# A change to a kernel

A Trainium2 kernel in raw Bass. Each change is traced through the code before it is run; then its result is given, and at the end why.

## The inputs

The reference program's inputs, by name, type and shape:

~~~text
x: float32 [32, 512, 64, 64]
L0_conv_conv1_w: float32 [128, 512]
L0_conv_bn1_g: float32 [128]
L0_conv_bn1_b: float32 [128]
L0_conv_bn1_m: float32 [128]
L0_conv_bn1_v: float32 [128]
L0_conv_q_w: float32 [64, 128]
L0_conv_bnq_g: float32 [64]
L0_conv_bnq_b: float32 [64]
L0_conv_bnq_m: float32 [64]
L0_conv_bnq_v: float32 [64]
L0_conv_k_w: float32 [16, 128]
L0_conv_v_w: float32 [32, 128]
L0_conv_bnv_g: float32 [32]
L0_conv_bnv_b: float32 [32]
L0_conv_bnv_m: float32 [32]
L0_conv_bnv_v: float32 [32]
L0_conv_emb: float32 [16, 15, 15]
L0_conv_bn2_g: float32 [128]
L0_conv_bn2_b: float32 [128]
L0_conv_bn2_m: float32 [128]
L0_conv_bn2_v: float32 [128]
L0_conv_conv3_w: float32 [512, 128]
L0_conv_bn3_g: float32 [512]
L0_conv_bn3_b: float32 [512]
L0_conv_bn3_m: float32 [512]
L0_conv_bn3_v: float32 [512]
~~~

## The kernel

This version passes the check below. Parts that the changes do not touch are left out, as marked.

~~~python
from contextlib import ExitStack
import concourse.bass as bass
from concourse.bass import OrderedEngineSet
from concourse import mybir
F32 = mybir.dt.float32
BF16 = mybir.dt.bfloat16
ALU = mybir.AluOpType
ACT = mybir.ActivationFunctionType
AX_X = mybir.AxisListType.X
P = 128
EPS = 1e-5
GROUPS = 32
R = 15
PAD = (R - 1) // 2
CHUNK = 1024
HALF = 512
NPART = 3
SPLIT = [(0, 0), (0, 1), (0, 2), (1, 0), (1, 1), (2, 0)]
NG = len(SPLIT)
BLK = 8
WROWS = 21
WCOLS = 22
TROWS = 6 * WROWS
UNITS = 6
TILE_OF = [0, 1, 2, 1, 2, 3]
HALF_OF = [0, 0, 0, 1, 1, 1]
VSLOT = [0, 1, 2, 0]
NS = 8
GUARD = 8
BY_DVE = {0: (5, 7), 1: (1, 3, 5), 2: (1, 3), 3: (3,), 4: (3,), 5: (1, 3, 5, 7)}
ACT_SLOTS = [(u, s) for u in range(UNITS) for s in range(NS) if s not in BY_DVE[u]]
DVE_SLOTS = [(u, s) for u in range(UNITS) for s in range(NS) if s in BY_DVE[u]]
STATS_AT = {1: (0, 0, 0, 0, 2, 2, 2, 2), 2: (1, 1, 1, 2, 1, 1, 2, 1), 3: (2, 2, 2, 2, 2, 2, 2, 0)}
VEC_TILES = [0, 2, 3, 6, 9, 12, 15]
POOL_TILES = [n for n in range(16) if n not in VEC_TILES]
NVEC, NPOOL = len(VEC_TILES), len(POOL_TILES)
HEAD = 1
def front_only():
    return ["gm", "gv", "c0", "nb", "c1", "q0", "k0", "c2", "q1", "k1", "c3", "q2", "k2", "q3", "k3", "cl", "cp"]
def lead_names():
    return [f"w0.{s}" for s in range(NS)] + ["r0", "r1"]
def mix_names():
    order = ["c0", "nb", "c1", "q0", "k0", "o0.0", "o0.1", "c2", "q1", "k1", "o0.2", "o0.3", "c3", "q2", "k2", "q3", "k3",
             "o1.0", "o1.1", "o1.2", "o1.3", "cl", "o2.0", "cp", "o2.1", "o2.2", "o2.3"]
    lead = lead_names()
    for t in range(4):
        order += [f"o3.{t}", lead[t]]
    return order + lead[4:]
def lam_names():
    return [f"w{u}.{s}" for u in range(1, UNITS) for s in range(NS)]
def placed(order, first=0):
    out, n = {}, first
    for name in order:
        if name[0] == "w":
            out[name] = int(name[3:]) % 2
        elif name[0] == "r":
            out[name] = int(name[1])
        elif name in ("gm", "gv"):
            out[name] = 1
        elif name.startswith("o3"):
            out[name] = 2 + int(name[3:]) % 2
        elif name == "cp":
            out[name] = out["cl"]
        else:
            out[name] = n % 4
            n += 1
    return out
def lambda_block(nc, x, w1, bn1, wq, bnq, wk, wv, bnv, emb, bn2, w3, bn3, out):
    B, C, H, W = x.shape
    N = H * W
    CT = C // P
    MID = w1.shape[0]
    QC = wq.shape[0]
    DK = wk.shape[0]
    DV = wv.shape[0]
    HEADS = QC // DK
    KV = DV + DK
    NCH = N // CHUNK
    NXB = W // BLK
    NYB = H // BLK
    XM = 10
    WPAD = W + 2 * PAD
    PT = N // P
    CPG = C // GROUPS
    KG = DK * NG
    ROW = NYB * DV
    PIX = BLK * BLK
    assert MID == P and HEADS * DV == P and DV == 32 and NCH == 4 and CT == 4 and HEADS == 4 and PIX == 64
    xv = x.rearrange("b (c p) h w -> b p c (h w)", p=P)
    ov = out.rearrange("b (c p) h w -> b p c (h w)", p=P)
    ctx = ExitStack()
    with ctx:
        def sb(name, shape, dt=F32):
            return ctx.enter_context(nc.sbuf_tensor(name, shape, dt))
        def sem(name):
            return ctx.enter_context(nc.semaphore(name))
        X = sb("X", [P, NCH, CT, CHUNK])
        region = sb("region", [P, 2 * 8192])
        Qt = sb("Qt", [P, HEADS * N], BF16)
        V = sb("V", [P, 3, NXB, ROW])
        S = sb("S", [P, HEADS, HALF])
# ... lines 102 to 110 left out
        E14 = sb("E14", [KG, 36], BF16)
        kS = sb("kS", [P, PT, DK])
        vbias = sb("vbias", [P, DV])
        st = sb("st", [P, CT, 2 * NCH, 6])
# ... lines 115 to 127 left out
        bcur = sb("bcur", [P, CT])
# ... lines 129 to 134 left out
        qD = nc.dram_tensor("q_parts", (QC, NPART, N), BF16, kind="Internal").ap()
        vD = nc.dram_tensor("v_windows", (WPAD, WROWS, ROW), F32, kind="Internal").ap()
        hD = nc.dram_tensor("lambda_sums", (2, NCH, DV, HEADS, HALF), F32, kind="Internal").ap()
        vR = nc.dram_tensor("v_rest", (WPAD, ROW), F32, kind="Internal").ap()
        Q = Qt[0:KG, :].rearrange("p (hc n b) -> p hc n b", hc=HEADS * NCH, n=PIX)
        Qg = Qt[0:KG, :].rearrange("p (h c n b) -> p h c n b", h=HEADS, c=NCH, n=PIX)
        low = Qt[96:96 + WCOLS, :].bitcast(F32)
        Vrem = low[:, 0:NXB * ROW].rearrange("p (xb r) -> p xb r", xb=NXB)
        Wrem = low[:, 2048:4096].rearrange("p (u h b n) -> p u h b n", u=2, h=HEADS, b=64)
        rep = low[0:DK, 4096:4096 + KG]
        clS = low[0:DK, 4096 + KG:4096 + KG + DV]
        Wt = region[:, :].rearrange("p (u h b n) -> p u h b n", u=2, h=HEADS, b=64)
        vS = region[:, 0:PT * DV].rearrange("p (n c) -> p n c", c=DV)
        o1 = 8192
        h1 = region[:, o1:o1 + 2048].rearrange("p (u n) -> p u n", u=2)
        T = [S[:, 0:2, :].rearrange("p h n -> p (h n)"), S[:, 2:4, :].rearrange("p h n -> p (h n)"), h1[:, 0, :], h1[:, 1, :]]
        q0 = region[0:QC, o1 + 2048:o1 + 4096].bitcast(BF16)
        q12 = region[QC:2 * QC, o1 + 2048:o1 + 6144].bitcast(BF16).rearrange("p (a n) -> p a n", a=2)
        vX = region[0:W, o1 + 4096:o1 + 4096 + BLK * XM * DV].rearrange("p (r m v) -> p r m v", r=BLK, m=XM)
        r1 = region[QC:2 * QC, o1 + 6144:o1 + 8192].rearrange("p (u n) -> p u n", u=2)
        o = 0
        w1r = region[:, o:o + C]; o += C
# ... lines 157 to 160 left out
        ident = region[:, o:o + P]; o += P
        rep0 = region[0:DK, o:o + KG].rearrange("k (a g) -> k a g", g=NG); o += KG
        six = region[0:DK, o:o + 2 * NG].rearrange("k (i g) -> k i g", g=NG); o += 2 * NG
        RR = R * R
        emb6 = region[0:KG, o:o + RR]; o += RR
# ... lines 166 to 168 left out
        ring = [ctx.enter_context(nc.psum_tensor(f"ring{i}", [P, CHUNK], F32)) for i in range(4)]
        def bank_of(k):
            return ring[2 + k // 2][:, (k % 2) * HALF:(k % 2 + 1) * HALF]
        setup_in = sem("setup_in")
        setup_mask = sem("setup_mask")
# ... lines 174 to 224 left out
        half_sum = sem("half_sum")
        half_relu = sem("half_relu")
        pool_out = sem("pool_out")
        dve_link = sem("dve_link")
        x_in = [sem(f"x_in{j}") for j in range(NCH)]
        res_in = [sem(f"res_in{j}") for j in range(NCH)]
        out_done = [sem(f"out_done{j}") for j in range(NCH)]
        q_out = [sem(f"q_out{j}") for j in range(NCH)]
        q_in = [sem(f"q_in{j}") for j in range(NCH)]
        v_out = sem("v_out")
        v_in = [sem(f"v_in{t}") for t in range(4)]
# ... lines 236 to 238 left out
        PRO = front_only() + lead_names()
        LAM = lam_names()[:-4] + ["gm"] + lam_names()[-4:-2] + ["gv"] + lam_names()[-2:]
        LAM_END = lam_names()
        MIX = mix_names()
        END = [f"o{n // 4}.{n % 4}" for n in range(16)]
        AT_PRO = placed(PRO)
        AT_MIX = placed(MIX)
        AT_LAM = placed(LAM)
        AT_LAM_END = placed(LAM_END)
        AT_END = {name: n % 4 for n, name in enumerate(END)}
        def moved(name, im):
            if name[0] == "w":
                at = (int(name[1]), int(name[3:]))
                if at in ACT_SLOTS:
                    return [(w_by_act, im * len(ACT_SLOTS) + ACT_SLOTS.index(at) + 1)]
                return [(w_by_dve, im * len(DVE_SLOTS) + DVE_SLOTS.index(at) + 1)]
            if name == "acc2":
                return [(sum_by_act, im * 4 + 3), (sum_by_dve, im * 4 + 3)]
            if name == "acc3":
                return [(sum_by_act, im * 4 + 4), (sum_by_dve, im * 4 + 4)]
            if name[0] == "o":
                n = int(name[1]) * CT + int(name[3:])
                if n in POOL_TILES:
                    return [(half_sum, im * NPOOL + HEAD + POOL_TILES.index(n) + 1)]
                return [(out_ready, im * NVEC + HEAD + VEC_TILES.index(n) + 1)]
            if name in ("gm", "gv", "nb", "r0", "r1", "cl", "cp"):
                s = {"gm": gmean_ready, "gv": gvar_ready, "nb": nb1_ready, "r0": rem_by_act, "r1": rem_by_dve,
                     "cl": cl_ready, "cp": clp_ready}[name]
                return [(s, im + 1)]
            return [({"c": h1_ready, "q": r1_ready, "k": vs_ready}[name[0]], im * NCH + int(name[1]) + 1)]
        def prior(order, at, before):
            holds, out = dict(before), {}
            for name in order:
                out[name] = holds.get(at[name])
                holds[at[name]] = name
            return out
        LAST_LEAD = {0: "r0", 1: "r1"}
        BEFORE_PRO = prior(PRO, AT_PRO, {})
        BEFORE_LAM = prior(LAM, AT_LAM, LAST_LEAD)
        BEFORE_LAM_END = prior(LAM_END, AT_LAM_END, LAST_LEAD)
        BEFORE_MIX = prior(MIX, AT_MIX, {0: "w5.6", 1: "w5.7", 2: "acc2", 3: "acc3"})
        BEFORE_END = prior(END, AT_END, {0: "w5.6", 1: "w5.7", 2: "acc2", 3: "acc3"})
        def image_of(name, b):
            if name[0] in "oa" or (name[0] == "w" and name[1] != "0"):
                return b
            return b + 1
        def image_lam(name, b):
            return b + 1 if name in ("gm", "gv") else b
        block = ctx.enter_context(nc.Block())
        @block.sync
        def _(sp):
            def load_x(im, j):
                sp.dma_start(X[:, j, :, :], xv[im, :, :, j * CHUNK:(j + 1) * CHUNK]).then_inc(x_in[j], 16)
            def reload(b, j):
                sp.dma_start(X[:, j, :, :], xv[b, :, :, j * CHUNK:(j + 1) * CHUNK]).then_inc(res_in[j], 16)
            def store_q(im, j):
                sp.wait_ge(qparts_ready, im * NCH + j + 1)
                cols = slice(j * CHUNK, (j + 1) * CHUNK)
                sp.dma_start(qD[:, 0, cols], q0[:, cols]).then_inc(q_out[j], 16)
                sp.dma_start(qD[:, 1:NPART, cols], q12[:, :, cols]).then_inc(q_out[j], 16)
            def load_q(im, j):
                sp.wait_ge(q_out[j], im * 32 + 32)
                for g, (a, _e) in enumerate(SPLIT):
                    dst = bass.AP(Qt, g * (HEADS * N) + j * CHUNK, [[NG * HEADS * N, DK], [N, HEADS], [1, CHUNK]])
                    sp.dma_start(dst, qD[:, a, j * CHUNK:(j + 1) * CHUNK].rearrange("(h k) n -> k h n", k=DK))\
                        .then_inc(q_in[j], 16)
            def store_v(im):
                sp.wait_ge(vpad_ready, im * 3 + 3)
                sp.wait_ge(vx_ready, im * (3 * NCH) + 3 * NCH)
                for a, n in ((0, 8), (8, 8), (16, 5)):
                    sp.dma_start(vD[PAD:PAD + W, a:a + n, :],
                                 vX[:, 0:n, a // BLK:a // BLK + NYB, :].rearrange("x r m v -> x r (m v)"))\
                        .then_inc(v_out, 16)
                sp.dma_start(vR[PAD:PAD + W, :], vX[:, 5, 2:2 + NYB, :].rearrange("x m v -> x (m v)"))\
                    .then_inc(v_out, 16)
            def load_v(im):
                sp.wait_ge(v_out, im * 64 + 64)
                for t in range(3):
                    src = bass.AP(vD.tensor, t * TROWS * ROW, [[ROW, P], [BLK * WROWS * ROW, NXB], [1, ROW]])
                    sp.dma_start(V[:, t, :, :], src).then_inc(v_in[t], 16)
                sp.dma_start(Vrem, bass.AP(vR.tensor, 0, [[ROW, WCOLS], [BLK * ROW, NXB], [1, ROW]])).then_inc(vrem_in, 16)
            def load_v3(b):
                sp.wait_ge(first_done, b + 1)
                for p0, n, col in ((0, 84, 18), (84, 42, 4)):
                    src = bass.AP(vD.tensor, col * WROWS * ROW, [[ROW, n], [BLK * WROWS * ROW, NXB], [1, ROW]])
                    sp.dma_start(V[p0:p0 + n, 0, :, :], src).then_inc(v_in[3], 16)
            def shuffle(b, i):
                sp.wait_ge(sum_by_act, b * 4 + 2 * i + 2)
                sp.wait_ge(sum_by_dve, b * 4 + 2 * i + 2)
                sp.dma_start(hD[i].rearrange("c v h n -> (c v) (h n)"), S[:, :, :].rearrange("p h n -> p (h n)"))\
                    .then_inc(h_out[i], 16)
                sp.wait_ge(h_out[i], b * 16 + 16)
                for h in range(HEADS):
                    sp.dma_start(h2[h * DV:(h + 1) * DV, :, i, :], hD[i, :, :, h, :].rearrange("c v n -> v c n"))\
                        .then_inc(h_in[i], 16)
            def store_out(b, n):
                j, t = divmod(n, CT)
                if n in POOL_TILES:
                    sp.wait_ge(pool_out, b * NPOOL + HEAD + POOL_TILES.index(n) + 1)
                else:
                    sp.wait_ge(out_ready, b * NVEC + HEAD + VEC_TILES.index(n) + 1)
                sp.dma_start(ov[b, :, t, j * CHUNK:(j + 1) * CHUNK], X[:, j, t, :]).then_inc(out_done[j], 16)
            for j in range(NCH):
                sp.sem_inc(out_done[j], HEAD)
# ... lines 343 to 348 left out
            emb_at = o - 2 * 128 - 2 * RR
            for g in range(NG):
                dst = bass.AP(region, g * 16384 + emb_at, [[NG * 16384, DK], [1, RR]])
                sp.dma_start(dst, emb.rearrange("k a b -> k (a b)")).then_inc(setup_in, 16)
            sp.wait_ge(setup_pool, 1)
            for n, (bn, size) in enumerate([(bn1, MID), (bn2, P), (bnq, QC), (bnv, DV)]):
                for a in range(4):
                    sp.dma_start(par[0:size, a, n:n + 1],
# ... lines 357 to 367 left out
                    n = min(BLK, WROWS - a)
                    sp.dma_start(vD[x0:x0 + PAD, a:a + n, :],
                                 vX[0:PAD, 0:n, 0:NYB, :].rearrange("x r m v -> x r (m v)")).then_inc(setup_vd, 16)
                sp.dma_start(vR[x0:x0 + PAD, :], vX[0:PAD, 0, 0:NYB, :].rearrange("x m v -> x (m v)"))\
                    .then_inc(setup_vd, 16)
            sp.wait_ge(setup_vd, 8 * 16)
            for j in range(NCH):
                store_q(0, j)
                load_q(0, j)
            store_v(0)
            load_v(0)
            def lam(b, last):
                if not last:
                    for j in range(NCH):
                        sp.wait_ge(out_done[j], b * (16 * CT) + HEAD)
                        load_x(b + 1, j)
                load_v3(b)
                shuffle(b, 0)
                shuffle(b, 1)
            with nc.Fori(0, B - 1, engines=OrderedEngineSet([sp.engine]), hint_back_edge=True,
                         head_slot={sp.engine: 0}) as b:
                lam(b, False)
                store_q(b + 1, 0)
                load_q(b + 1, 0)
                store_out(b, 0)
                store_out(b, 1)
                store_q(b + 1, 1)
                load_q(b + 1, 1)
                store_out(b, 2)
                store_q(b + 1, 2)
                store_out(b, 3)
                store_q(b + 1, 3)
                load_q(b + 1, 2)
                load_q(b + 1, 3)
                store_v(b + 1)
                for n in range(4, 8):
                    store_out(b, n)
                load_v(b + 1)
                for n in range(8, 16):
                    store_out(b, n)
            e = B - 1
            for j in range(NCH):
                sp.wait_ge(out_done[j], e * (16 * CT) + HEAD)
                reload(e, j)
            lam(e, True)
            for n in range(16):
                store_out(e, n)
            for j in range(NCH):
                sp.wait_ge(out_done[j], B * 16 * CT + HEAD)
        N_SETUP_IN = 16 * (5 + NG + 16 + 4 * CT)
        @block.tensor
        def _(pe):
            def take(at, before, name, image, b):
                last = before[name]
                if last is not None:
                    for s, value in moved(last, image(last, b)):
                        pe.wait_ge(s, value)
                return ring[at[name]]
            def taps(u, xo, yo):
                v = int(yo == BLK - 1)
                if TILE_OF[u] == 3:
                    return E3[:, v, xo - 4, GUARD - yo:GUARD - yo + TROWS]
                e0 = GUARD + (6 * TILE_OF[u] - xo + 3) * WROWS - yo
                return Ep[:, v, e0:e0 + TROWS]
            def weights(dst, u, s):
                for i in range(4):
                    pix = 4 * s + i
                    xo, yo = 4 * HALF_OF[u] + pix // BLK, pix % BLK
                    last = nc.tensor.matmul(dst[0:TROWS, i * 256:(i + 1) * 256], taps(u, xo, yo),
                                            Q[:, :, xo * BLK + yo, :], start=(i % 2 == 0), stop=True,
                                            skip_group_check=True)
                last.then_inc(w_full, 1)
            def weights_rest(dst, half):
                for i in range(4):
                    xo = 4 * half + i
                    last = nc.tensor.matmul(dst[96:96 + WCOLS, i * 256:(i + 1) * 256], E14[:, 7 - xo:7 - xo + WCOLS],
                                            Q[:, :, xo * BLK + BLK - 1, :], start=(i % 2 == 0), stop=True,
                                            skip_group_check=True)
                last.then_inc(rem_full, 1)
            def front(name, dst, im):
                kind, j = name[0], int(name[1])
                if kind == "c":
                    for hh in range(2):
                        for c in range(CT):
                            last = nc.tensor.matmul(dst[:, hh * HALF:(hh + 1) * HALF], w1e[:, c, :],
                                                    X[:, j, c, hh * HALF:(hh + 1) * HALF],
                                                    start=(c == 0), stop=(c == CT - 1))
                    last.then_inc(c_full, 1)
                elif kind == "q":
                    pe.wait_ge(h1_ready, im * NCH + j + 1)
                    for hh in range(2):
                        last = nc.tensor.matmul(dst[0:QC, hh * HALF:(hh + 1) * HALF], wqT[:, :],
                                                h1[:, j % 2, hh * HALF:(hh + 1) * HALF], start=True, stop=True)
                    last.then_inc(q_full, 1)
                else:
                    for i in range(CHUNK // P):
                        last = nc.tensor.matmul(dst[:, i * KV:(i + 1) * KV], h1[:, j % 2, i * P:(i + 1) * P],
                                                wkvT[:, :], start=True, stop=True)
                    last.then_inc(k_full, 1)
            def small(name, dst, im):
# ... lines 468 to 471 left out
                elif name == "nb":
# ... lines 473 to 475 left out
                    last.then_inc(nb_full, 1)
                elif name == "cl":
                    for i in range(PT):
                        last = nc.tensor.matmul(dst[96:96 + DK, 0:DV], kS[:, i, :], vS[:, i, :],
                                                start=(i == 0), stop=(i == PT - 1))
                    last.then_inc(cl_full, 1)
# ... lines 482 to 484 left out
            def wait_for(name, im):
# ... lines 486 to 489 left out
                elif name == "c0":
                    pe.wait_ge(w1e_ready, im + 1)
                    for i in range(NCH):
                        pe.wait_ge(x_in[i], im * 16 + 16)
                elif name == "cl":
                    pe.wait_ge(soft_ready, im * NCH + NCH)
                elif name == "cp":
                    pe.wait_ge(cl_ready, im + 1)
                elif name == "w0.0":
                    for j in range(NCH):
                        pe.wait_ge(q_in[j], im * (16 * NG) + 16 * NG)
            def conv3(name, dst):
                j, t = int(name[1]), int(name[3:])
                for yb in range(2):
                    src = h2[:, j, :, yb * 256:(yb + 1) * 256].rearrange("p u (s n) -> p s u n", n=4)
                    last = nc.tensor.matmul(dst[:, yb * HALF:(yb + 1) * HALF], w3T[:, t, :], src, start=True, stop=True)
                last.then_inc(o_full, 1)
            def step(at, before, name, image, b):
# ... lines 508 to 514 left out
                elif name[0] == "w":
                    weights(dst, int(name[1]), int(name[3:]))
                elif name in ("r0", "r1"):
                    weights_rest(dst, int(name[1]))
                elif name in ("gm", "gv", "nb", "cl", "cp"):
                    small(name, dst, im)
                else:
                    front(name, dst, im)
            def content(half):
                for k in range(4):
                    for c in range(NCH):
                        nc.tensor.matmul(bank_of(k)[c * DV:(c + 1) * DV, :]
                                         .rearrange("p (b h n) -> p h n b", b=4, h=HEADS), CLp[:, :],
                                         Qg[:, :, c, half * 32:half * 32 + 32, 4 * k:4 * k + 4],
                                         start=True, stop=False, skip_group_check=True)
            def rest(half, i):
                for g in range(4 * i, 4 * i + 4):
                    for c in range(NCH):
                        dst = bank_of(g // 4)[c * DV:(c + 1) * DV, (g % 4) * P:(g % 4 + 1) * P]
                        yb, xb = 2 * c + g // 8, g % 8
                        nc.tensor.matmul(dst.rearrange("p (h x y) -> p h x y", h=HEADS, x=4)[:, :, :, BLK - 1],
                                         Vrem[:, xb, yb * DV:(yb + 1) * DV], Wrem[:, half, :, c * 16 + g, :],
                                         start=False, stop=False, skip_group_check=True)
            def lam(b, with_next):
                before = BEFORE_LAM if with_next else BEFORE_LAM_END
                for u in range(UNITS):
                    t = TILE_OF[u]
                    for i in range(4):
                        if u < UNITS - 1:
                            for s in (2 * i, 2 * i + 1):
                                name = f"w{u + 1}.{s}"
                                weights(take(AT_LAM, before, name, image_lam, b), u + 1, s)
                        if i == 0:
                            if u == 0:
                                pe.wait_ge(half_sum, b * NPOOL + HEAD)
                                pe.wait_ge(out_ready, b * NVEC + HEAD)
                                pe.wait_ge(clp_ready, b + 1)
                            if u == 3:
                                pe.wait_ge(sum_by_act, b * 4 + 2)
                                pe.wait_ge(sum_by_dve, b * 4 + 2)
                            if u in (0, 3):
                                content(HALF_OF[u])
                            if u == 1:
                                pe.wait_ge(vrem_in, b * 16 + 16)
                                pe.wait_ge(rem_by_act, b + 1)
                                pe.wait_ge(rem_by_dve, b + 1)
                            if u < 3:
                                pe.wait_ge(v_in[t], b * 16 + 16)
                            elif t == 3:
                                pe.wait_ge(v_in[3], b * 32 + 32)
                            pe.wait_ge(w_by_act, b * len(ACT_SLOTS) + sum(a[0] <= u for a in ACT_SLOTS))
                            pe.wait_ge(w_by_dve, b * len(DVE_SLOTS) + sum(a[0] <= u for a in DVE_SLOTS))
                        for g in range(4 * i, 4 * i + 4):
                            for c in range(NCH):
                                yb, xb = 2 * c + g // 8, g % 8
                                last = nc.tensor.matmul(bank_of(i)[c * DV:(c + 1) * DV, (g % 4) * P:(g % 4 + 1) * P],
                                                        V[0:TROWS, VSLOT[t], xb, yb * DV:(yb + 1) * DV],
                                                        Wt[0:TROWS, u % 2, :, c * 16 + g, :],
                                                        start=False, stop=(u % 3 == 2), skip_group_check=True)
                        if u % 3 == 1:
                            rest(HALF_OF[u], i)
                        if u % 3 == 2:
                            last.then_inc(sum_full, 1)
                        elif u == 0 and i == 3:
                            last.then_inc(first_done, 1)
                        if with_next and (u, i) == (UNITS - 2, 1):
                            step(AT_LAM, before, "gm", image_lam, b)
                        if with_next and (u, i) == (UNITS - 2, 2):
                            step(AT_LAM, before, "gv", image_lam, b)
# ... lines 584 to 594 left out
            def at_image(name, b):
                return b
            for name in PRO:
                step(AT_PRO, BEFORE_PRO, name, at_image, 0)
# ... lines 599 to 610 left out
        def move_weights(engine_copy, at, u, s):
            src = ring[at][0:TROWS, :].rearrange("p (n hb) -> p hb n", n=4)
            dst = Wt[0:TROWS, u % 2, :, :, 4 * s:4 * s + 4].rearrange("p h b n -> p (h b) n")
            return engine_copy(dst, src)
        def move_rest(engine_copy, at, half):
            src = ring[at][96:96 + WCOLS, :].rearrange("p (n hb) -> p hb n", n=4)
            return engine_copy(Wrem[:, half, :, :, :].rearrange("p h b n -> p (h b) n"), src)
        def move_sums(engine_copy, k):
            src = bank_of(k).rearrange("p (g h x y) -> p g h y x", g=4, h=HEADS, x=4)
            dst = S[:, :, (k // 2) * 256:(k // 2 + 1) * 256].rearrange("p h (y b x) -> p b h y x", y=BLK, x=4)
            return engine_copy(dst[:, 4 * (k % 2):4 * (k % 2) + 4, :, :, :], src)
        @block.scalar
        def _(act):
            def bn2_relu(b, j):
                if j == 0:
                    for i in range(2):
                        act.wait_ge(h_in[i], b * 64 + 64)
                part = h2[:, j, :, :].rearrange("p u n -> p (u n)")
                nc.scalar.activation(part, part, ACT.Relu, bias=pbi[:, 1:2], scale=psc[:, 1:2]).then_inc(h2_ready, 1)
            def softmax_exp(im, j):
                cols = slice(j * (CHUNK // P), (j + 1) * (CHUNK // P))
                act.wait_ge(kmax_done, im * NCH + j + 1)
                nc.scalar.activation(kS[:, cols, :], kS[:, cols, :], ACT.Exp).then_inc(kexp_done, 1)
            def spread_v(im, j):
                act.wait_ge(vs_ready, im * NCH + j + 1)
                a = 2 * j
                even = vS[0:W, :, :].rearrange("p (a i) v -> p i a v", i=4)
                odd = vS[W:2 * W, :, :].rearrange("p (a i) v -> p i a v", i=4)
                nc.scalar.copy(vX[:, 0:8:2, a + 1:a + 3, :], odd[:, :, a:a + 2, :]).then_inc(vx_ready, 1)
                nc.scalar.copy(vX[:, 1:7:2, a + 1:a + 3, :], even[:, 1:4, a:a + 2, :]).then_inc(vx_ready, 1)
                nc.scalar.copy(vX[:, 7, a:a + 2, :], even[:, 0, a:a + 2, :]).then_inc(vx_ready, 1)
            def relu_half(b, n):
                i = POOL_TILES.index(n)
                act.wait_ge(half_sum, b * NPOOL + HEAD + i + 1)
                nc.scalar.activation(T[i % 4], T[i % 4], ACT.Relu,
                                     bias=bcur[:, n % CT:n % CT + 1]).then_inc(half_relu, 1)
            def slot(at, im, u, s):
                act.wait_ge(w_full, im * (UNITS * NS) + u * NS + s + 1)
                move_weights(nc.scalar.copy, at, u, s).then_inc(w_by_act, 1)
            def sums(b, half, k):
                act.wait_ge(sum_full, b * 8 + half * 4 + k + 1)
                if k == 0:
                    if half == 0:
                        act.wait_ge(pool_out, b * NPOOL + HEAD)
                    else:
                        act.wait_ge(h_out[0], b * 16 + 16)
                move_sums(nc.scalar.copy, k).then_inc(sum_by_act, 1)
            def lam(b, with_next):
                act.wait_ge(v_out, b * 64 + 64)
                act.wait_ge(pool_out, b * NPOOL + HEAD)
                if with_next:
                    nc.scalar.activation(early[:, :], gvar[:, :], ACT.Sqrt)
                for u in range(UNITS):
                    if u < UNITS - 1:
                        for s in range(NS):
                            if (u + 1, s) in ACT_SLOTS:
                                slot(AT_LAM[f"w{u + 1}.{s}"], b, u + 1, s)
                            if u == 2 and s == 4:
                                sums(b, 0, 0)
                            if u == 2 and s == 7:
                                sums(b, 0, 2)
                            if with_next and (u, s) == (UNITS - 2, 6):
                                sqrt_of_var(b + 1)
                    else:
                        sums(b, 1, 0)
                        sums(b, 1, 2)
            def front(name, at, im, with_reload):
                kind, j = name[0], int(name[1])
                src = ring[at[name]]
                if kind == "c":
                    if j == 0:
                        act.wait_ge(nb1_ready, im + 1)
                    if j >= 2:
                        act.wait_ge(k_full, im * NCH + j - 1)
                    act.wait_ge(c_full, im * NCH + j + 1)
                    nc.scalar.activation(h1[:, j % 2, :], src[:, :], ACT.Relu, bias=nb1[:, 0:1]).then_inc(h1_ready, 1)
                    if with_reload:
                        act.dma_start(X[:, j, :, :], xv[im - 1, :, :, j * CHUNK:(j + 1) * CHUNK]).then_inc(res_in[j], 16)
                elif kind == "q":
                    act.wait_ge(q_full, im * NCH + j + 1)
                    for yb in range(2):
                        psum = src[0:QC, yb * HALF:(yb + 1) * HALF].rearrange("p (y b x) -> p x y b", y=BLK, x=BLK)
                        dst = q0[:, j * CHUNK:(j + 1) * CHUNK].rearrange("p (x y u b) -> p u x y b", x=BLK, y=BLK, u=2)
                        last = nc.scalar.activation(dst[:, yb, :, :, :], psum, ACT.Identity, bias=pbi[0:QC, 2:3])
                    last.then_inc(qh_ready, 1)
                else:
                    act.wait_ge(r1_ready, im * NCH + j + 1)
                    nc.scalar.copy(q12[:, 0, j * CHUNK:(j + 1) * CHUNK], r1[:, j % 2, :]).then_inc(qm_done, 1)
                    spread_v(im, j)
                    softmax_exp(im, j)
            def lead(name, at, im):
                if name[0] == "r":
                    if name == "r0":
                        act.wait_ge(rem_full, im * 2 + 1)
                        move_rest(nc.scalar.copy, at[name], 0).then_inc(rem_by_act, 1)
                elif (0, int(name[3:])) in ACT_SLOTS:
                    slot(at[name], im, 0, int(name[3:]))
            def keys_out(at, im):
                act.wait_ge(cl_full, im + 1)
                nc.scalar.copy(clS, ring[at["cl"]][96:96 + DK, 0:DV]).then_inc(cl_ready, 1)
            def sqrt_of_var(im):
                act.wait_ge(gvar_ready, im + 1)
                nc.scalar.activation(rstd[:, :], gvar[:, :], ACT.Sqrt).then_inc(sqrt_done, 1)
            act.wait_ge(setup_dve, 1)
            nc.scalar.activation(psc[:, :], par[:, 3, :], ACT.Sqrt).then_inc(setup_act, 1)
            sqrt_of_var(0)
            act.wait_ge(setup_vd, 8 * 16)
            for name in PRO:
                if name[0] in "wr":
                    lead(name, AT_PRO, 0)
                elif name == "cl":
                    keys_out(AT_PRO, 0)
                elif name[0] in "cqk" and name[1] in "0123":
                    front(name, AT_PRO, 0, False)
            with nc.Fori(0, B - 1, engines=OrderedEngineSet([act.engine]), hint_back_edge=True,
                         head_slot={act.engine: 0}) as b:
                lam(b, True)
                late = []
                for name in MIX:
                    if name[0] in "wr":
                        lead(name, AT_MIX, b + 1)
                    elif name == "cl":
                        keys_out(AT_MIX, b + 1)
                    elif name[0] in "cqk" and name[1] in "0123":
                        front(name, AT_MIX, b + 1, True)
                    for n in late:
                        relu_half(b, n)
                    late = []
                    if name == "c0":
                        bn2_relu(b, 0)
                        bn2_relu(b, 1)
                    if name == "k0":
                        bn2_relu(b, 2)
                        bn2_relu(b, 3)
                    if name[0] == "o" and int(name[1]) * CT + int(name[3:]) in POOL_TILES:
                        late.append(int(name[1]) * CT + int(name[3:]))
                assert not late
            lam(B - 1, False)
            for j in range(NCH):
                bn2_relu(B - 1, j)
            for n in POOL_TILES:
                relu_half(B - 1, n)
        @block.vector
        def _(dve):
            class Chain:
                def __init__(self, base):
                    self.base, self.n = base, 0
                def __call__(self, ins):
                    self.n += 1
                    ins.then_inc(dve_link, 1)
                    dve.wait_ge(dve_link, self.base + self.n)
            def newton(chain, v, r, t):
                for _ in range(2):
                    chain(nc.vector.tensor_tensor(t, r, r, ALU.mult))
                    chain(nc.vector.tensor_tensor(t, t, v, ALU.mult))
                    chain(nc.vector.tensor_scalar(t, t, -0.5, 1.5, ALU.mult, ALU.add))
                    chain(nc.vector.tensor_tensor(r, r, t, ALU.mult))
            def stats_part(im, n):
                j, hh, c = n // 8, n // 4 % 2, n % 4
                if n % 8 == 0:
                    dve.wait_ge(x_in[j], im * 16 + 16)
                return nc.vector.bn_stats(st[:, c, 2 * j + hh, :], X[:, j, c, hh * HALF:(hh + 1) * HALF])
            def gn_aggregate(chain, last, im):
                chain(last)
                nc.vector.memset(gtmp[:, :], 0.0)
                for c in range(CT):
                    done = nc.vector.bn_aggr(mv[:, c, :], st[:, c, :, :].rearrange("p a s -> p (a s)"))
                done.then_inc(stats_ready, 1)
            def gn_mean(chain, at, im):
                dve.wait_ge(gm_full, im + 1)
                nc.vector.tensor_copy(gmean[:, :], ring[at["gm"]][:, 0:CT]).then_inc(gmean_ready, 1)
                dve.wait_ge(gmean_ready, im + 1)
                chain(nc.vector.tensor_tensor(gtmp[:, :], mv[:, :, 0], gmean[:, :], ALU.subtract))
                chain(nc.vector.tensor_tensor(gtmp[:, :], gtmp[:, :], gtmp[:, :], ALU.mult))
                nc.vector.tensor_tensor(gve[:, :], gtmp[:, :], mv[:, :, 1], ALU.add).then_inc(gve_ready, 1)
            def gn_var(at, im):
                dve.wait_ge(gv_full, im + 1)
                nc.vector.tensor_scalar(gvar[:, :], ring[at["gv"]][:, 0:CT], EPS, None, ALU.add).then_inc(gvar_ready, 1)
# ... lines 789 to 797 left out
            def gn_bias(at, im):
                dve.wait_ge(nb_full, im + 1)
                nc.vector.tensor_tensor(nb1[:, :], pbi[:, 0:1], ring[at["nb"]][:, 0:1], ALU.subtract).then_inc(nb1_ready, 1)
            def keep_for_output(chain):
                chain(nc.vector.tensor_copy(rcur[:, :], rstd[:, :]))
                chain(nc.vector.tensor_scalar(r1cur[:, :], rstd[:, :], 1.0, None, ALU.add))
                chain(nc.vector.tensor_copy(bcur[:, :], bnew[:, :]))
            def slot(at, im, u, s):
                dve.wait_ge(w_full, im * (UNITS * NS) + u * NS + s + 1)
                move_weights(nc.vector.tensor_copy, at, u, s).then_inc(w_by_dve, 1)
            def sums(b, half, k):
                dve.wait_ge(sum_full, b * 8 + half * 4 + k + 1)
                if k == 1:
                    if half == 0:
                        dve.wait_ge(pool_out, b * NPOOL + HEAD)
                    else:
                        dve.wait_ge(h_out[0], b * 16 + 16)
                move_sums(nc.vector.tensor_copy, k).then_inc(sum_by_dve, 1)
            def lam(chain, b, with_next):
                n = 0
                dve.wait_ge(v_out, b * 64 + 64)
                dve.wait_ge(pool_out, b * NPOOL + HEAD)
                for u in range(UNITS):
                    if u < UNITS - 1:
                        for s in range(NS):
                            if (u + 1, s) in DVE_SLOTS:
                                slot(AT_LAM[f"w{u + 1}.{s}"], b, u + 1, s)
                            if with_next and (u, s) == (UNITS - 2, 3):
                                gn_mean(chain, AT_LAM, b + 1)
                            if with_next and (u, s) == (UNITS - 2, 5):
                                gn_var(AT_LAM, b + 1)
                            if u == 2 and s == 6:
                                sums(b, 0, 1)
                            if u == 3 and s == 0:
                                sums(b, 0, 3)
                            if with_next and u in STATS_AT:
                                for _ in range(STATS_AT[u][s]):
                                    last = stats_part(b + 1, n)
                                    n += 1
                                    if n == 8 * NCH:
                                        gn_aggregate(chain, last, b + 1)
                    else:
                        if with_next:
                            assert n == 8 * NCH
                            gn_rstd(chain, b + 1)
                        sums(b, 1, 1)
                        sums(b, 1, 3)
            def k_chunk(j):
                n = CHUNK // P
                k, m = kS[:, j * n:(j + 1) * n, :], kst[:, j * n:(j + 1) * n]
                return k, m, m.unsqueeze(2).to_broadcast([P, n, DK])
            def softmax_sum(chain, im, j):
                k, m, spread = k_chunk(j)
                dve.wait_ge(kexp_done, im * NCH + j + 1)
                chain(nc.vector.reduce_sum(m, k, AX_X))
                chain(nc.vector.reciprocal(m, m))
                nc.vector.tensor_tensor(k, k, spread, ALU.mult).then_inc(soft_ready, 1)
            def front(chain, name, at, im):
                kind, j = name[0], int(name[1])
                src = ring[at[name]]
                if kind == "q":
                    if j:
                        softmax_sum(chain, im, j - 1)
                    dve.wait_ge(q_full, im * NCH + j + 1)
                    dve.wait_ge(qh_ready, im * NCH + j + 1)
                    if j >= 2:
                        dve.wait_ge(qparts_ready, im * NCH + j - 1)
                    for yb in range(2):
                        psum = src[0:QC, yb * HALF:(yb + 1) * HALF].rearrange("p (y b x) -> p x y b", y=BLK, x=BLK)
                        hi = q0[:, j * CHUNK:(j + 1) * CHUNK].rearrange("p (x y u b) -> p u x y b", x=BLK, y=BLK, u=2)
                        low = r1[:, j % 2, :].rearrange("p (x y u b) -> p u x y b", x=BLK, y=BLK, u=2)
                        last = nc.vector.scalar_tensor_tensor(low[:, yb, :, :, :], psum, pbi[0:QC, 2:3],
                                                              hi[:, yb, :, :, :], ALU.add, ALU.subtract)
                    last.then_inc(r1_ready, 1)
                elif kind == "k":
                    dve.wait_ge(k_full, im * NCH + j + 1)
                    n = CHUNK // P
                    kv = src[:, 0:n * KV].rearrange("p (n c) -> p n c", c=KV)
                    chain(nc.vector.tensor_copy(kS[:, j * n:(j + 1) * n, :], kv[:, :, DV:KV]))
                    nc.vector.tensor_tensor(vS[:, j * n:(j + 1) * n, :], kv[:, :, 0:DV],
                                            vbias[:, :].unsqueeze(1).to_broadcast([P, n, DV]),
                                            ALU.add).then_inc(vs_ready, 1)
                    k, m, spread = k_chunk(j)
                    chain(nc.vector.reduce_max(m, k, AX_X))
                    nc.vector.tensor_tensor(k, k, spread, ALU.subtract).then_inc(kmax_done, 1)
# ... lines 883 to 891 left out
            def output(chain, name, at, b):
# ... lines 893 to 898 left out
                if n in POOL_TILES:
                    i = POOL_TILES.index(n)
                    if i >= 4:
                        dve.wait_ge(pool_out, b * NPOOL + HEAD + i - 3)
                    elif i < 2:
                        dve.wait_ge(h_out[1], b * 16 + 16)
                    nc.vector.scalar_tensor_tensor(T[i % 4], X[:, j, t, :], rcur[:, t:t + 1],
                                                   src[:, :], ALU.mult, ALU.add).then_inc(half_sum, 1)
                else:
# ... lines 908 to 911 left out
                    nc.vector.scalar_tensor_tensor(X[:, j, t, :], src[:, :], bcur[:, t:t + 1], X[:, j, t, :],
                                                   ALU.add, ALU.max).then_inc(out_ready, 1)
            def lead(name, at, im):
                if name == "w0.0":
                    dve.wait_ge(vx_ready, im * (3 * NCH) + 3 * NCH)
                if name[0] == "r":
                    if name == "r1":
                        dve.wait_ge(rem_full, im * 2 + 2)
                        move_rest(nc.vector.tensor_copy, at[name], 1).then_inc(rem_by_dve, 1)
                elif (0, int(name[3:])) in DVE_SLOTS:
                    slot(at[name], im, 0, int(name[3:]))
            def mixed(chain, order, at, b, im):
                for name in order:
                    if name[0] in "wr":
                        lead(name, at, im)
                    elif name[0] == "o":
                        output(chain, name, at, b)
                    elif name == "nb":
                        gn_bias(at, im)
                    elif name == "cp":
                        content(chain, name, at, im)
                    elif name[0] in "qk":
                        front(chain, name, at, im)
                        if name == "k3":
                            softmax_sum(chain, im, NCH - 1)
# ... lines 937 to 966 left out
            by_dx = Esel.rearrange("p (a b) -> p b a", a=R)
            for i, rows in ((0, R), (1, R - 1)):
                dst = Ep[:, i, GUARD + 3 * WROWS:GUARD + (3 + R) * WROWS].rearrange("p (b a) -> p b a", a=WROWS)
                chain(nc.vector.tensor_copy(dst[:, :, 0:rows], by_dx[:, :, 0:rows]))
            nc.vector.tensor_copy(E14[:, 7:7 + R], Esel[:, (R - 1) * R:R * R])
            for i in range(2):
                for xo in range(4, 8):
                    for n, col, length in ((0, 18, 84), (84, 4, 42)):
                        e0 = GUARD + (col - xo + 3) * WROWS
                        last = nc.vector.tensor_copy(E3[:, i, xo - 4, GUARD + n:GUARD + n + length],
                                                     Ep[:, i, e0:e0 + length])
            chain(last)
            dve.wait_ge(setup_pe, 1)
            nc.vector.tensor_copy(w1T[:, :, :].rearrange("p c n -> p (c n)"), ring[0][:, 0:HALF])
            nc.vector.tensor_copy(w3T[:, :, :].rearrange("p c n -> p (c n)"), ring[0][:, HALF:2 * HALF])
            nc.vector.tensor_copy(wqT[:, :], ring[1][:, 0:QC])
            nc.vector.tensor_copy(wkvT[:, :], ring[1][:, QC:QC + KV])
            chain(nc.vector.tensor_copy(vbias[:, :], ring[1][:, P:P + DV]))
            for n in range(8 * NCH):
                last = stats_part(0, n)
            gn_aggregate(chain, last, 0)
            gn_mean(chain, AT_PRO, 0)
            gn_var(AT_PRO, 0)
            gn_rstd(chain, 0)
            mixed(chain, PRO, AT_PRO, 0, 0)
            keep_for_output(chain)
            pre = chain.n
            LOOP_LINKS = 37
            with nc.Fori(0, B - 1, engines=OrderedEngineSet([dve.engine]), hint_back_edge=True,
                         head_slot={dve.engine: 0}) as b:
                chain = Chain(b * LOOP_LINKS + pre)
                lam(chain, b, True)
                mixed(chain, MIX, AT_MIX, b, b + 1)
                keep_for_output(chain)
                assert chain.n == LOOP_LINKS, chain.n
            chain = Chain((B - 1) * LOOP_LINKS + pre)
            lam(chain, B - 1, False)
            mixed(chain, END, AT_END, B - 1, B)
        @block.gpsimd
        def _(pool):
            nc.gpsimd.memset(par[:, :, :], 1.0).then_inc(setup_pool, 1)
            nc.gpsimd.memset(ident, 0.0).then_inc(setup_pool, 1)
            pool.wait_ge(setup_pool, 2)
            nc.gpsimd.affine_select(out=ident, in_=ident, compare_op=ALU.not_equal, fill=1.0, base=0,
                                    pattern=[[-1, P]], channel_multiplier=1).then_inc(setup_pool, 1)
            nc.gpsimd.memset(six, 0.0).then_inc(setup_gp, 1)
            n = 1
            for i in range(2):
                for gg in range(NG):
                    if SPLIT[gg][1] > i:
                        pool.wait_ge(setup_gp, n)
                        nc.gpsimd.memset(six[:, i, gg:gg + 1], -1.0).then_inc(setup_gp, 1)
                        n += 1
            pool.wait_ge(setup_gp, n)
            nc.gpsimd.memset(rep0, 0.0).then_inc(setup_pool, 1)
            pool.wait_ge(setup_pool, 4)
            nc.gpsimd.affine_select(out=rep0, in_=rep0, compare_op=ALU.not_equal, fill=1.0, base=0,
                                    pattern=[[-1, DK], [0, NG]], channel_multiplier=1).then_inc(setup_gp, 1)
            nc.gpsimd.memset(grp[:, :], 1.0 / CPG).then_inc(setup_gp, 1)
            n += 2
            gv = grp[:, :].rearrange("p (a c) -> p a c", c=CPG)
            pool.wait_ge(setup_gp, n)
            nc.gpsimd.affine_select(out=gv, in_=gv, compare_op=ALU.is_ge, fill=0.0, base=0,
                                    pattern=[[-CPG, P // CPG], [0, CPG]], channel_multiplier=1).then_inc(setup_gp, 1)
            n += 1
            pool.wait_ge(setup_gp, n)
            nc.gpsimd.affine_select(out=gv, in_=gv, compare_op=ALU.is_ge, fill=0.0, base=CPG - 1,
                                    pattern=[[CPG, P // CPG], [0, CPG]], channel_multiplier=-1).then_inc(setup_pool, 1)
            def pad_v(im, after, value):
                pool.wait_ge(after, value)
                pool.wait_ge(pool_out, im * NPOOL + HEAD)
                pool.sem_inc(vpad_turn, 1)
                nc.gpsimd.memset(vX[:, 0:7, 0, :], 0.0).then_inc(vpad_ready, 1)
                nc.gpsimd.memset(vX[:, 7, 8, :], 0.0).then_inc(vpad_ready, 1)
                nc.gpsimd.memset(vX[:, 0:6, 9, :], 0.0).then_inc(vpad_ready, 1)
            def split_q(im, j):
                cols = slice(j * CHUNK, (j + 1) * CHUNK)
                pool.wait_ge(qm_done, im * NCH + j + 1)
                nc.gpsimd.tensor_tensor(q12[:, 1, cols], r1[:, j % 2, :], q12[:, 0, cols], ALU.subtract)\
                    .then_inc(qparts_ready, 1)
            def add_x(b, n):
                j, t = divmod(n, CT)
                i = POOL_TILES.index(n)
                pool.wait_ge(half_relu, b * NPOOL + i + 1)
                nc.gpsimd.tensor_tensor(X[:, j, t, :], X[:, j, t, :], T[i % 4], ALU.add).then_inc(pool_out, 1)
            def mixed(b):
                last, outs = "v", 0
                for name in MIX:
                    if name[0] == "k":
                        if last == "v":
                            pool.wait_ge(vpad_ready, b * 3 + 6)
                        elif last == "o":
                            pool.wait_ge(pool_out, b * NPOOL + HEAD + outs)
                        split_q(b + 1, int(name[1]))
                        last = "k"
                    elif name[0] == "o" and int(name[1]) * CT + int(name[3:]) in POOL_TILES:
                        if last == "k":
                            pool.wait_ge(qparts_ready, (b + 1) * NCH + splits)
                        elif last == "v":
                            pool.wait_ge(vpad_ready, b * 3 + 6)
                        add_x(b, int(name[1]) * CT + int(name[3:]))
                        last, outs = "o", outs + 1
                    if name[0] == "k":
                        splits = int(name[1]) + 1
# ... lines 1071 to 1082 left out
_IN = ["x"] + ["L0_conv_" + n for n in (
    "conv1_w bn1_g bn1_b bn1_m bn1_v q_w bnq_g bnq_b bnq_m bnq_v k_w v_w bnv_g bnv_b bnv_m bnv_v emb "
    "bn2_g bn2_b bn2_m bn2_v conv3_w bn3_g bn3_b bn3_m bn3_v").split()]
def kernel(**inputs):
# ... lines 1087 to 1091 left out
    for name in _IN:
        a = np.ascontiguousarray(inputs[name])
        arrays[name + "_dram"] = a
        ap[name.replace("L0_conv_", "")] = nc.dram_tensor(name + "_dram", a.shape, mybir.dt.from_np(a.dtype),
                                                          kind="ExternalInput").ap()
    out = nc.dram_tensor("out_dram", inputs["x"].shape, F32, kind="ExternalOutput").ap()
# ... lines 1098 to 1100 left out
    got = run_bass_kernel_spmd(nc, [arrays], core_ids=[0])
    return got.results[0]["out_dram"]
~~~

## The check

Each version is built for the chip and then run in the instruction-level simulator with its race detector on. The run must end, and the outputs must be finite and agree with the reference within bounds. A version can fail by a data race, a semaphore race, a deadlock, NaN or inf, wrong values, a read of memory that it has not written, or a refusal by the build. The simulator fills memory that was never written with NaN and refuses most reads of bytes that still belong to an earlier tile.

## Change 1, to the kernel above

~~~diff
--- before.py
+++ after.py
@@ -27,7 +27,7 @@
 VSLOT = [0, 1, 2, 0]
 NS = 8
 GUARD = 8
-BY_DVE = {0: (5, 7), 1: (1, 3, 5), 2: (1, 3), 3: (3,), 4: (3,), 5: (1, 3, 5, 7)}
+BY_DVE = {0: (3, 5), 1: (1, 3, 5), 2: (1, 3), 3: (3,), 4: (3,), 5: (1, 3, 5, 7)}
 ACT_SLOTS = [(u, s) for u in range(UNITS) for s in range(NS) if s not in BY_DVE[u]]
 DVE_SLOTS = [(u, s) for u in range(UNITS) for s in range(NS) if s in BY_DVE[u]]
 STATS_AT = {1: (0, 0, 0, 0, 2, 2, 2, 2), 2: (1, 1, 1, 2, 1, 1, 2, 1), 3: (2, 2, 2, 2, 2, 2, 2, 0)}
@@ -38,14 +38,14 @@
 def front_only():
     return ["gm", "gv", "c0", "nb", "c1", "q0", "k0", "c2", "q1", "k1", "c3", "q2", "k2", "q3", "k3", "cl", "cp"]
 def lead_names():
-    return [f"w0.{s}" for s in range(NS)] + ["r0", "r1"]
+    return ["w0.0", "w0.1", "w0.2", "w0.3", "r0", "r1", "w0.4", "w0.5", "w0.6", "w0.7"]
 def mix_names():
     order = ["c0", "nb", "c1", "q0", "k0", "o0.0", "o0.1", "c2", "q1", "k1", "o0.2", "o0.3", "c3", "q2", "k2", "q3", "k3",
-             "o1.0", "o1.1", "o1.2", "o1.3", "cl", "o2.0", "cp", "o2.1", "o2.2", "o2.3"]
-    lead = lead_names()
+             "o1.0", "o1.1", "o1.2", "o1.3", "cl", "o2.0", "cp", "o2.1", "o2.2", "w0.0", "o2.3", "w0.1"]
+    lead = lead_names()[2:]
     for t in range(4):
-        order += [f"o3.{t}", lead[t]]
-    return order + lead[4:]
+        order += [f"o3.{t}", lead[2 * t], lead[2 * t + 1]]
+    return order
 def lam_names():
     return [f"w{u}.{s}" for u in range(1, UNITS) for s in range(NS)]
 def placed(order, first=0):
@@ -57,7 +57,7 @@
             out[name] = int(name[1])
         elif name in ("gm", "gv"):
             out[name] = 1
-        elif name.startswith("o3"):
+        elif name.startswith("o3") or name in ("o2.2", "o2.3"):
             out[name] = 2 + int(name[3:]) % 2
         elif name == "cp":
             out[name] = out["cl"]
@@ -272,7 +272,7 @@
                 out[name] = holds.get(at[name])
                 holds[at[name]] = name
             return out
-        LAST_LEAD = {0: "r0", 1: "r1"}
+        LAST_LEAD = {0: "w0.6", 1: "w0.7"}
         BEFORE_PRO = prior(PRO, AT_PRO, {})
         BEFORE_LAM = prior(LAM, AT_LAM, LAST_LEAD)
         BEFORE_LAM_END = prior(LAM_END, AT_LAM_END, LAST_LEAD)
@@ -398,12 +398,11 @@
                 store_out(b, 3)
                 store_q(b + 1, 3)
                 load_q(b + 1, 2)
-                load_q(b + 1, 3)
                 store_v(b + 1)
-                for n in range(4, 8):
+                for n in range(4, 7):
                     store_out(b, n)
                 load_v(b + 1)
-                for n in range(8, 16):
+                for n in range(7, 16):
                     store_out(b, n)
             e = B - 1
             for j in range(NCH):
@@ -705,6 +704,12 @@
                         move_rest(nc.scalar.copy, at[name], 0).then_inc(rem_by_act, 1)
                 elif (0, int(name[3:])) in ACT_SLOTS:
                     slot(at[name], im, 0, int(name[3:]))
+            def load_q(im, j):
+                act.wait_ge(q_out[j], im * 32 + 32)
+                for g, (a, _e) in enumerate(SPLIT):
+                    dst = bass.AP(Qt, g * (HEADS * N) + j * CHUNK, [[NG * HEADS * N, DK], [N, HEADS], [1, CHUNK]])
+                    act.dma_start(dst, qD[:, a, j * CHUNK:(j + 1) * CHUNK].rearrange("(h k) n -> k h n", k=DK))\
+                        .then_inc(q_in[j], 16)
             def keys_out(at, im):
                 act.wait_ge(cl_full, im + 1)
                 nc.scalar.copy(clS, ring[at["cl"]][96:96 + DK, 0:DV]).then_inc(cl_ready, 1)
@@ -731,6 +736,7 @@
                         lead(name, AT_MIX, b + 1)
                     elif name == "cl":
                         keys_out(AT_MIX, b + 1)
+                        load_q(b + 1, NCH - 1)
                     elif name[0] in "cqk" and name[1] in "0123":
                         front(name, AT_MIX, b + 1, True)
                     for n in late:
@@ -997,6 +1003,7 @@
                 chain = Chain(b * LOOP_LINKS + pre)
                 lam(chain, b, True)
                 mixed(chain, MIX, AT_MIX, b, b + 1)
+                dve.wait_ge(half_relu, b * NPOOL + NPOOL)
                 keep_for_output(chain)
                 assert chain.n == LOOP_LINKS, chain.n
             chain = Chain((B - 1) * LOOP_LINKS + pre)
~~~

### Trace

1. The hunks, in order.
 - `BY_DVE[0]` goes from (5, 7) to (3, 5): slots w0.3 and w0.7 swap engines. Semaphores `w_by_act`, `w_by_dve`.
 - `lead_names` puts r0, r1 after w0.3. `mix_names` puts w0.0 after o2.2, w0.1 after o2.3, then two leads after each o3 tile.
 - `placed` pins o2.2, o2.3 to ring 2 and ring 3.
 - `LAST_LEAD` becomes w0.6, w0.7.
 - SP drops `load_q(b + 1, 3)`, and `store_out` 7 moves behind `load_v`.
 - ACT gains `load_q`, called after `keys_out` in the loop: `Qt`, `qD`, `q_out[3]`, `q_in[3]`.
 - DVE gains `dve.wait_ge(half_relu, b * NPOOL + NPOOL)` before `keep_for_output` (`bcur`).

2. Ring placement in MIX by hand: c0 0, nb 1, c1 2, q0 3, k0 0, o0.0 1, o0.1 2, c2 3, q1 0, k1 1, o0.2 2, o0.3 3, c3 0, q2 1, k2 2, q3 3, k3 0, o1.0 1, o1.1 2, o1.2 3, o1.3 0, cl 1, o2.0 2, cp 1, o2.1 3, o2.2 2, w0.0 0, o2.3 3, w0.1 1, o3.0 2, w0.2 0, w0.3 1, o3.1 3, r0 0, r1 1, o3.2 2, w0.4 0, w0.5 1, o3.3 3, w0.6 0, w0.7 1. `prior` is computed from the same table: w0.0 waits for o1.3 (tile 7, `half_sum`), w0.1 for cp (`clp_ready`), o2.2 for o2.0, o2.3 for o2.1, r0 for w0.2, r1 for w0.3, w0.4 for `rem_by_act`, w0.5 for `rem_by_dve`. Every reuse of a ring has its evacuation wait.

3. Does lam start from the right holders? Ring 0 last holds w0.6 and ring 1 w0.7, as `LAST_LEAD` says. Both are now in `ACT_SLOTS`, and `image_lam` gives b, so w1.0 waits `w_by_act >= b*len + 7 - 1`: (0,6) is index 4 among 0,1,2,4,6,7, value +5, and (0,7) gives +6. ACT performs them in that order, r0 counting on another semaphore. Rings 2 and 3 still end with o3.2 and o3.3, covered by `half_sum` and `out_ready` at u == 0.

4. PSUM bits. r0 writes partitions 96 to 117 with `start=(i % 2 == 0)`, then w0.4 writes 0 to 125, also starting each bank. The Trainium skill's PSUM page states that a starting matmul clears the bits of its bank over the quadrants it writes, so w0.4's first matmul per bank clears all four quadrants before the second, non-starting one. No stale sum arises.

5. w0.0 now writes `Wt[:, 0]` before o2.3. `Wt[:, 0]` is region columns 0 to 8191, `Wt[:, 1]` 8192 to 16383. Who else holds the lower half? `vS` (columns 0 to 1023), read by `spread_v` on ACT and by the cl matmuls. ACT waits `cl_full` in `keys_out` first. DVE's first slot is w0.3; it has already waited `vx_ready` at w0.0 and then waits `w_full` of a matmul that PE runs after cl. T[2] and T[3] lie in `h1`, the upper half, so live output tiles are untouched by w0.*.

6. Upper half: w1.* in the next lam overwrites `q0`, `q12`, `r1`, `vX`, T[2], T[3]. Are the q stores finished, now that SP no longer waits `q_out[3]`? ACT waits `act.wait_ge(q_out[j], im * 32 + 32)` before its loads, PE waits all four `q_in` at w0.0, and both copying engines wait `w_full` after it. `vX` and T stay guarded by `v_out` and `pool_out` at the head of lam.

7. ACT's `load_q`. For b = 0, im = 1 the wait is 64: 32 from the prologue plus two DMAs of image 1. It is the full total, so no partial count can meet it. SP's next increments of `q_out[3]` need `qparts_ready`, hence `qm_done` from ACT's next k3, after this wait. Six DMAs of 16 give `q_in[3]` 96 per image, matching PE's `16 * NG`. The next batch is issued after ACT consumed `w_full` behind PE's wait. The prologue's image 0 still loads from SP.

8. Does the load overwrite a Q still in use? Readers are PE's `weights`, `weights_rest` and `content` of image b. SP issues `store_q` only after `shuffle(b, 1)` waited `sum_by_act` and `sum_by_dve` at b*4+4, and ACT also waited `c_full` behind lam. `qD` chunk 3 is rewritten only after the next `qparts_ready`, long after `q_in[3]` was consumed. The destination is partitions 0 to 95; `Wrem`, `clS`, `rep` sit from partition 96. ACT issues plain same-dtype DMAs, which the skill's DMA page allows on that queue, and ACT already issues the reload.

9. Could it hang? ACT at cl waits `q_out[3]`, with `relu_half` of tile 7 still pending in `late`. The store needs split_q(3) on Pool, before every o1 add, and SP past `store_out` 0 to 3, whose only pool tile is 1, relu'd far earlier. None needs tile 7. PE's w0.0 then needs `q_in[0..2]` from SP, all issued before `store_v` and `store_out` 4. Closed by that SP order.

10. ACT and DVE order afterwards. ACT: w0.0, relu 10, w0.1, relu 11, w0.2, r0 (after o3.1), relu 13, w0.4, relu 14, w0.6, w0.7; `late` is empty at the end, so the assert holds. DVE's tile 11 (i = 6) waits pool_out for three adds (through tile 5), tile 13 for tile 7, tile 14 for tile 8; all were relu'd before or at cp. PE's r0 needs w0.2 from ACT, which needs relu 11, which needs o2.3, earlier on PE. No cycle.

11. Does `Wrem` suffer from the earlier r0 and r1? PE's `rest` of image b ended in lam; the next `rest` waits `rem_by_act` and `rem_by_dve` at b+1. `rem_full` values im*2+1 and im*2+2 keep their order.

12. `bcur` is read by ACT's `relu_half` and rewritten by DVE. With r0 no longer last, is the order lost? `half_relu` has no HEAD; nine relus per image give b*9+9 when tile 14 is done, exactly the new wait. The next increment needs a `half_sum` from DVE afterwards. The wait adds no link, so `LOOP_LINKS` stays 37.

13. SP: `load_v` ahead of store 7 writes `V`, last read in lam b, and waits `v_out` im*64+64. Stores 7 to 15 follow, so all sixteen tiles are stored and `out_done` totals stand. Parts of `step`, `wait_for`, `content` and `output` are left out.

14. No fault found. The riskiest new access is ACT's DMA into `Qt` for chunk 3, closed by `act.wait_ge(q_out[j], im * 32 + 32)` behind SP's shuffle waits, and on the reading side by PE's `q_in` wait at w0.0. Next is the `bcur` overwrite, closed by the `half_relu` wait. The version is expected to pass.

Verdict before the run: it passes the check (chance of passing: 84 in 100).

### Result

The version passed the check. It also gave the right result on a Trainium2 chip.

## Why change 1 passed

A near version failed with a data race:

~~~text
RaceCondition: Single-core race (core 0)
WRITE(bcur) without proper synchronization with prior op READ(bcur) which is Activation instruction #136, but this WRITE is only synchronized with Activation instructions through #135.
Prior Instruction I-3162 : ACT Activation wait:S[half_sum]>=R[Activation_tmp_3159] out=[dt.float32@region_set+9216:[[16384, 128], [1, 1024]]] in=[dt.float32@region_set+9216:[[16384, 128], [1, 1024]], dt.float32@bcur_set+1:[[4, 128], [1, 1]], 1, 0] func=ActivationFunctionType.Relu  update:S[half_relu]++1
[cut]
~~~

From that version to this one:

~~~diff
--- before.py
+++ after.py
@@ -1004,4 +1004,5 @@
                 lam(chain, b, True)
                 mixed(chain, MIX, AT_MIX, b, b + 1)
+                dve.wait_ge(half_relu, b * NPOOL + NPOOL)
                 keep_for_output(chain)
                 assert chain.n == LOOP_LINKS, chain.n
~~~

The easiest place to break is `bcur`. ACT's `relu_half` reads it as bias, and DVE's `keep_for_output` rewrites it at the end of the loop body.

In the passing kernel r0 and r1 came last. PE's r0 first took ring 0 from w0.6, which ACT moved after relu 14. DVE's r1 then waited `rem_full`, so DVE ran behind every relu.

The change puts r0 before relu 13 on ACT. DVE's last lead is now w0.5. Its `w_full` follows PE's w0.4, whose take waits only for `rem_by_act` of r0. Nothing else printed orders DVE behind relu 13 or 14.

The near version shows this. The message names a read at `region_set+9216`, which is T[3], and at `bcur_set+1`. Among the pool tiles T[3] serves 7 and 13, and column 1 fits only 13, so the reader is relu 13. The write was ordered only through #135, likely r0. Relu 14 is likely exposed too; the message does not name it.

`dve.wait_ge(half_relu, b * NPOOL + NPOOL)` closes both: nine relus per image, with the ninth at tile 14. The rule, that a rewrite must be ordered behind the last reader, comes from the message.

The trace in hindsight. The forecast was right. Step 12 decided it: it asked whether moving r0 lost the `bcur` order and closed that with the `half_relu` wait at b*9+9. It did not trace which relus were exposed; the message shows relu 13.

Step 3 is false where it says w1.0 waits "`b*len + 7 - 1`". w0.6 has index 4, so the wait is b*len + 5, as the same sentence later has it; +6 belongs to w0.7.

Step 11's "at b+1" is off by one: `pe.wait_ge(rem_by_act, b + 1)` is the wait of image b's own `rest`, and the next `rest`, in image b+1, waits for b+2. Its conclusion stands.

Step 8's "partitions 0 to 95" rests on DK, which is 16 by the printed shape of `L0_conv_k_w`. The pass settles the doubts of steps 8 and 9 about ACT's new load for the simulator; the chip's right result is a separate run.

To carry over. When slots are reordered or moved between engines, check which waits ordered a per-image rewrite behind its last reader only through the old order. Here that was `bcur` behind `relu_half`.
